# A change to a kernel

A Trainium2 kernel in raw Bass. Each change is traced through the code before it is run; then its result is given, and at the end why.

## The inputs

From the reference program:

~~~python
kernel_name = 'mk_xattn_ffn_d4_seqx_r4_e07c26'
~~~

The reference program's inputs, by name, type and shape:

~~~text
x: float32 [2, 1024, 256]
ctx_1024: float32 [2, 77, 256]
mask_BxSxS2_bk1: bool [2, 1024, 77]
mask_BxS2_bk0: bool [2, 77]
L0_xattn_Wq: float32 [16, 16, 64]
L0_xattn_bq: float32 [16, 64]
L0_xattn_Wk: float32 [16, 16, 64]
L0_xattn_bk: float32 [16, 64]
L0_xattn_Wv: float32 [16, 16, 64]
L0_xattn_bv: float32 [16, 64]
L0_xattn_Wo: float32 [256, 1024]
L0_xattn_bo: float32 [256]
L0_ffn_router_w: float32 [64, 256]
L0_ffn_w_gate: float32 [64, 256, 192]
L0_ffn_w_up: float32 [64, 256, 192]
L0_ffn_w_down: float32 [64, 192, 256]
L0_ffn_ws_gate_up: float32 [256, 384]
L0_ffn_ws_down: float32 [192, 256]
L1_xattn_Wq: float32 [256, 256]
L1_xattn_bq: float32 [256]
L1_xattn_Wk: float32 [256, 256]
L1_xattn_bk: float32 [256]
L1_xattn_Wv: float32 [256, 256]
L1_xattn_bv: float32 [256]
L1_xattn_Wo: float32 [256, 256]
L1_xattn_bo: float32 [256]
L1_ffn_wqkv: float32 [2, 256, 1536]
L1_ffn_q_scale: float32 [2, 64]
L1_ffn_k_scale: float32 [2, 64]
L1_ffn_wo: float32 [2, 512, 256]
L1_ffn_ln_g: float32 [2, 256]
L1_ffn_ln_b: float32 [2, 256]
L1_ffn_w1: float32 [2, 256, 1364]
L1_ffn_b1: float32 [2, 1364]
L1_ffn_w2: float32 [2, 682, 256]
L1_ffn_b2: float32 [2, 256]
L2_xattn_Wq: float32 [256, 256]
L2_xattn_bq: float32 [256]
L2_xattn_Wk: float32 [256, 256]
L2_xattn_bk: float32 [256]
L2_xattn_Wv: float32 [256, 256]
L2_xattn_bv: float32 [256]
L2_xattn_Wo: float32 [256, 256]
L2_xattn_bo: float32 [256]
L2_ffn_Wg: float32 [256, 8]
L2_ffn_W1: float32 [8, 256, 1024]
L2_ffn_b1: float32 [8, 1024]
L2_ffn_W2: float32 [8, 1024, 256]
L2_ffn_b2: float32 [8, 256]
L3_xattn_Wq: float32 [256, 1024]
L3_xattn_Wkv: float32 [256, 2048]
L3_xattn_Wo: float32 [1024, 256]
L3_xattn_bo: float32 [256]
L3_ffn_Wg: float32 [256, 8]
L3_ffn_bg: float32 [8]
L3_ffn_W1: float32 [8, 256, 1024]
L3_ffn_b1: float32 [8, 1024]
L3_ffn_W2: float32 [8, 1024, 256]
L3_ffn_b2: float32 [8, 256]
~~~

## The kernel

This version passes the check below. Parts that the changes do not touch are left out, as marked.

~~~python
from contextlib import ExitStack
import numpy as np
import concourse.bass as bass
from concourse import mybir
F32 = mybir.dt.float32
BF16 = mybir.dt.bfloat16
U8 = mybir.dt.uint8
U32 = mybir.dt.uint32
I32 = mybir.dt.int32
ALU = mybir.AluOpType
ACT = mybir.ActivationFunctionType
AX = mybir.AxisListType.X
P = 128
B, S, D = 2, 1024, 256
T = B * S // P
TB = S // P
# ... lines 17 to 22 left out
        self.sem, self.names, self.n = sem, names, len(names)
    def at(self, t, name):
        return (t + 2) * self.n + self.names.index(name) + 1
# ... lines 26 to 52 left out
class Scope:
    def __init__(self, k, ctx, name):
        self.k, self.nc, self.ctx, self.name = k, k.nc, ctx, name
    def sb(self, name, shape, dt=F32):
        return self.ctx.enter_context(self.nc.sbuf_tensor(f"{self.name}_{name}", shape, dt))
# ... lines 58 to 65 left out
    def lasting_sems(self, name, n=2):
        return [self.k.ctx.enter_context(self.nc.semaphore(f"{self.name}_{name}{u}")) for u in range(n)]
# ... lines 68 to 122 left out
        self.fold = nc.dram_tensor(f"{a.name}_dram_fold", (P, a.heads, B, DC, J), F32, kind="Internal").ap()
        self.vw = nc.dram_tensor(f"{a.name}_dram_vw", (B, a.hj, D), F32, kind="Internal").ap()
        self.row = nc.dram_tensor(f"{a.name}_dram_row", (self.nrow,), F32, kind="Internal").ap()
        self.parts = nc.dram_tensor(f"{a.name}_dram_parts", (3, self.nrow), BF16, kind="Internal").ap()
def fold_contexts(nc, k, s, block, jobs, direct=None):
# ... lines 128 to 136 left out
        rows = max(p for p in range(1, P + 1) if j.out.nrow % p == 0)
# ... lines 138 to 148 left out
    bo_in, row_in, split, parts_out = s.sem("boin"), s.sem("rowin"), s.sem("split"), s.sem("partsout")
# ... lines 150 to 184 left out
    def _(pe):
        slots, n_heads = 0, 0
        for j in tensors:
            a, n, w = j.a, j.n, j.w
            pe.wait_ge(j.loaded, 16 * 7)
            first = slots
# ... lines 191 to 200 left out
            for h in range(a.heads):
                ps, vps = a_ps[n_heads % 3], v_ps[n_heads % 3]
                pe.wait_ge(kv_done, first + a.parts[h][-1][0] + 1)
# ... lines 204 to 248 left out
    def _(dve):
        dve.wait_ge(row_in, 16 * len(tensors))
        for i, j in enumerate(tensors):
# ... lines 252 to 269 left out
class Ahead:
    def __init__(self, k, m, d):
        self.m, self.d = m, d
        self.ctx = ExitStack()
        s = Scope(k, self.ctx, m.name + "w")
        self.router_in, self.weights_in = s.lasting_sems("in")
# ... lines 276 to 284 stand in the diff
            self.top, self.pos = s.sb("top", [P, T, 8]), s.sb("pos", [P, T, m.top])
            self.rows = [s.sb(f"rows{i}", [P, PAYLOAD]) for i in range(6)]
            self.scattered = s.lasting_sems("scattered", len(self.rows))
            self.wgu = [s.sb(f"wgu{i}", [P, 2 * DC, 2 * m.hidden]) for i in range(4)]
            self.wgu_in = s.lasting_sems("wguin", len(self.wgu))
            self.xb = [s.sb(f"xb{i}", [P, 2, PAYLOAD]) for i in range(4)]
            self.x_in = s.lasting_sems("xin", len(self.xb))
# ... lines 292 to 296 left out
        if m is not M0:
# ... lines 298 to 300 left out
            self.owner = s.sb("owner", [1, m.ntiles], I32)
# ... lines 302 to 326 left out
def x_statistics(nc, k, block):
    s = Scope(k, k.ctx, "x")
    k.x_in, = s.lasting_sems("in", 1)
# ... lines 330 to 336 left out
def load_x(nc, k, block, after=None):
# ... lines 338 to 342 left out
def attention(nc, k, a, d):
    first = a.name not in k.folded
    local = k.local = Local(k, k.local_inputs) if a.name == "a1" and k.local_inputs else None
    ahead = None
    if a.name in k.experts_after:
        ahead = k.ahead = Ahead(k, *k.experts_after[a.name])
    with ExitStack() as ctx:
# ... lines 350 to 359 left out
        before, k.uncombined = k.uncombined, None
# ... lines 361 to 374 left out
        probs, probs_t = s.pair("probs", [P, a.hj]), s.pair("probst", [P, nch, P])
        mx, total, inv = s.pair("mx", [P, a.heads]), s.pair("total", [P, a.heads]), s.pair("inv", [P, a.heads])
        turned_ps, out_ps = s.bank("turned"), s.bank("out")
        score_ps = [s.bank(f"score{g}") for g in range(3)]
        pt_ps = [s.bank(f"pt{g}") for g in range(3)]
        quads = [range(q, min(q + 4, nch)) for q in range(0, nch, 4)]
        if a.mask:
# ... lines 382 to 386 left out
            ready = s.sem("maskready")
# ... lines 388 to 393 left out
        maxed = s.steps("maxed", *(f"g{g}" for g in range(ngr)))
        exped = s.steps("exped", *(f"g{g}" for g in range(ngr)))
        scaled = s.steps("scaled", "inv", "probs")
        p_turned = s.steps("pturned", *(f"q{q}" for q in range(len(quads))))
# ... lines 398 to 408 left out
        if before:
            K = 2
# ... lines 411 to 413 left out
            gathered = s.lasting_sems("gathered")
# ... lines 415 to 420 left out
        with nc.Block() as block:
            @block.sync
            def _(sp):
                if ahead:
                    ahead.load_router(sp)
                if before:
# ... lines 427 to 429 left out
                if not first:
                    sp.dma_start(fold[:, :, :, :, :], src.fold).then_inc(fold_in, 16)
                for c, (c0, rows) in enumerate(a.chunks):
# ... lines 433 to 435 left out
                if a.mask == "tokens":
                    for u in range(2):
                        sp.sem_inc(mask_in[u], 16)
                    def load(t, u):
                        sp.wait_ge(masking.sem, masking.at(t - 2, masking.names[-1]))
                        sp.dma_start(drop[u][:, :], d["mask"][bass.ts(t, P), :]).then_inc(mask_in[u], 16)
                    pipeline(sp, T, *later((0, load)))
# ... lines 443 to 450 stand in the diff
                            sp.dma_start(got[u][:, i, :], before.ahead.sums[i][bass.ds(t * P + 1, P), :]).then_inc(gathered[u], 16)
                    pipeline(sp, T, (0, load_sums))
                if local:
                    local.load_first(sp)
            @block.vector
            def _(dve):
                for st in (normed, masking, maxed, scaled, added):
                    dve.sem_inc(st.sem, 2 * st.n)
                if a.mask:
                    nc.vector.memset(masked[:, :], MASKED).then_inc(ready, 1)
                    dve.wait_ge(ready, 1)
                if a.mask == "keys":
                    dve.wait_ge(mask_in[0], 16)
                    nc.vector.tensor_scalar(factor[:, :, :], keys[:, :, :], 0.0, None, ALU.not_equal).then_inc(ready, 1)
                    nc.vector.tensor_scalar(addend[:, :, :], keys[:, :, :], 0.0, MASKED, ALU.is_equal, ALU.mult).then_inc(ready, 1)
                    dve.wait_ge(ready, 3)
                def index(t, u):
                    reuse(dve, gathered, t, u, K)
                    nc.vector.tensor_copy(slot[u][:, :], row(before.slots, t)).then_inc(indexed.sem, 1)
                def combine_before(t, u):
# ... lines 471 to 475 left out
                    else:
                        for i in range(K):
                            if i:
                                done("0")
                            nc.vector.scalar_tensor_tensor(row(k.x, t), got[u][:, i, :], before.weights[:, bass.ts(t, 1), i], row(k.x, t),
# ... lines 481 to 500 left out
                def mask_scores(t, u):
                    for g, (h0, h1) in enumerate(a.groups):
# ... lines 503 to 506 left out
                        nc.vector.copy_predicated(
                            score_ps[g][:, 0:(h1 - h0) * J].rearrange("p (h j) -> p h j", j=J),
                            drop[u][:, :].unsqueeze(1).broadcast_to([P, h1 - h0, J]),
                            masked[:, 0:(h1 - h0) * J].rearrange("p (h j) -> p h j", j=J)).then_inc(masking.sem, 1)
                def mask_keys(t, u):
                    ps = score_ps[0][:, 0:J]
                    dve.wait_ge(scored.sem, scored.at(t, "g0"))
                    nc.vector.tensor_tensor(ps, ps, row(factor, t // TB), ALU.mult).then_inc(masking.sem, 1)
                    dve.wait_ge(masking.sem, masking.at(t, "mul"))
                    nc.vector.tensor_tensor(ps, ps, row(addend, t // TB), ALU.add).then_inc(masking.sem, 1)
                def maxima(t, u):
                    dve.wait_ge(exped.sem, exped.at(t - 2, exped.names[-1]))
                    for g, (h0, h1) in enumerate(a.groups):
# ... lines 520 to 523 left out
                        nc.vector.tensor_reduce(mx[u][:, h0:h1], score_ps[g][:, 0:(h1 - h0) * J].rearrange("p (h j) -> p h j", j=J),
                                                AX, ALU.max, negate=True).then_inc(maxed.sem, 1)
# ... lines 526 to 588 left out
            if ahead:
                @block.gpsimd
                def _(pool):
# ... lines 592 to 595 left out
                    def gather(t, u):
# ... lines 597 to 600 left out
                        for i in range(K):
                            nc.gpsimd.indirect_dma_start(got[u][:, i, :], None, before.ybuf[:, :], bass.IndirectOffsetOnAxis(slot[u][:, i:i + 1], 0),
                                                         bounds_check=before.m.rows - 1, oob_is_err=False).then_inc(gathered[u], 16)
# ... lines 604 to 613 left out
            def _(act):
# ... lines 615 to 620 left out
                def exp(t, u):
                    act.wait_ge(p_turned.sem, p_turned.at(t - 2, p_turned.names[-1]))
                    for g, (h0, h1) in enumerate(a.groups):
                        act.wait_ge(maxed.sem, maxed.at(t, f"g{g}"))
# ... lines 625 to 628 left out
                def copy_p(t, u):
                    for q, cs in enumerate(quads):
                        act.wait_ge(p_turned.sem, p_turned.at(t, f"q{q}"))
# ... lines 632 to 656 left out
            def _(pe):
# ... lines 658 to 702 left out
                def turn_p(t, u):
                    pe.wait_ge(scaled.sem, scaled.at(t, "probs"))
                    for q, cs in enumerate(quads):
# ... lines 706 to 710 left out
                        last.then_inc(p_turned.sem, 1)
# ... lines 712 to 739 left out
        self.ntiles, self.act, self.group = ntiles, act, group
        self.rows = ntiles * tile
M0 = Experts("m0", 64, 8, 192, 128, P, 64, ACT.Silu, 4)
# ... lines 743 to 747 left out
SUM_ROWS = 2560
TOP_EPS = 1e-12
PROB_CHUNKS = [(c, min(P, 16 * J - c)) for c in range(0, 16 * J, P)]
HEADS_OF = [(c0 // J, (c0 + n - 1) // J + 1) for c0, n in PROB_CHUNKS]
HEAD_GROUPS = [(0, 6), (6, 12), (12, 16)]
QUADS = [range(0, 4), range(4, 8), range(8, 10)]
LH_OUT = 16 * 17
def low_rank_attention(nc, k, name, d):
    m, md = k.experts_after[name]
    E, K = m.e, m.top
    HJ = 16 * J
    ahead = k.ahead = Ahead(k, m, md)
    R = len(ahead.rows)
    with ExitStack() as ctx:
# ... lines 762 to 776 left out
        probs, probs_t = s.pair("probs", [P, HJ]), s.pair("probst", [P, len(PROB_CHUNKS), P])
        mx, inv, o, o_t = s.pair("mx", [P, 16]), s.pair("inv", [P, 16]), s.pair("o", [P, D]), s.pair("ot", [P, DC, P])
# ... lines 779 to 782 left out
        slotf, over = s.sb("slotf", [P, K]), s.sb("over", [P, K])
        shifted, exped_top, sum_top = s.pair("shifted", [P, K]), s.pair("expedtop", [P, K]), s.pair("sumtop", [P, 1])
# ... lines 785 to 790 left out
        score_ps = [s.bank(f"score{g}") for g in range(3)]
# ... lines 792 to 794 left out
        rows_made, rows_copied, wp_made, wp_copied, split, parts_in = (s.sem(n) for n in ("rowsmade", "rowscopied", "wpmade", "wpcopied", "split", "partsin"))
        parts_out = s.sem("partsout")
        k.x_in, = s.lasting_sems("xin", 1)
        scaled_k, rooted = s.sem("scaledk"), s.sem("rooted")
        normed, turned, copied, scored = s.sem("normed"), s.sem("turned"), s.sem("copied"), s.sem("scored")
        masking, maxed, exped = s.sem("masking"), s.sem("maxed"), s.sem("exped")
        p_turned, p_copied, valued, inverted, unloaded = s.sem("pturned"), s.sem("pcopied"), s.sem("valued"), s.sem("inverted"), s.sem("unloaded")
        o_turned, o_copied, y_made, added = s.sem("oturned"), s.sem("ocopied"), s.sem("ymade"), s.sem("added")
        restat, powered, renormed, returned, recopied = (s.sem(n) for n in ("restat", "powered", "renormed", "returned", "recopied"))
        routed, logged, ranked, summed, counted, picking, placed = (s.sem(n) for n in ("routed", "logged", "ranked", "summed", "counted", "picking", "placed"))
        shifting, softened, weighing = s.sem("shifting"), s.sem("softened"), s.sem("weighing")
        parts_dram = nc.dram_tensor(f"{name}_dram_parts", (3, 16, B * J), BF16, kind="Internal").ap()
        bo_dram = nc.dram_tensor(f"{name}_dram_bo", (3, D), BF16, kind="Internal").ap()
# ... lines 808 to 812 left out
        def heads(ps, h0, h1):
            return ps[:, 0:(h1 - h0) * J].rearrange("p (h j) -> p h j", j=J)
        with nc.Block() as block:
            @block.sync
            def _(sp):
# ... lines 818 to 839 left out
                sp.dma_start(bo3[:, :], bo_dram).then_inc(parts_in, 16)
                for q in range(len(ahead.wgu)):
                    ahead.load_gate_up(sp, q)
# ... lines 843 to 849 stand in the diff
                                 k.x[:, 2 * p:2 * p + 2, :]).then_inc(ahead.x_stored, 16)
            @block.gpsimd
            def _(pool):
# ... lines 853 to 855 left out
                for i, total in enumerate(ahead.sums):
                    for c in range(0 if i else SUM_ROWS // 512 - 1, SUM_ROWS // 512):
                        pool.dma_start(total[c * 512:(c + 1) * 512, :].rearrange("(p a) d -> p (a d)", p=P), k.zeros[:, 0:4 * D]).then_inc(ahead.sum_zeroed, 16)
# ... lines 859 to 866 left out
                def scatter(t):
                    pool.wait_ge(placed, t + 1)
                    pool.wait_ge(weighing, 2 * (t + 1))
                    for i in range(K):
                        nc.gpsimd.indirect_dma_start(k.slot_buffers[m.name][0][:, :], bass.IndirectOffsetOnAxis(ahead.slots[:, t, i:i + 1], 0),
                                                     ahead.rows[t % R][:, :], None,
                                                     bounds_check=m.rows - 1, oob_is_err=False).then_inc(ahead.scattered[t % R], 16)
# ... lines 874 to 879 left out
            def _(dve):
# ... lines 881 to 927 left out
                def mask(t, g):
                    h0, h1 = HEAD_GROUPS[g]
                    dve.wait_ge(scored, NG * t + g + 1)
                    nc.vector.copy_predicated(heads(score_ps[g], h0, h1), drop[:, t, :].unsqueeze(1).broadcast_to([P, h1 - h0, J]),
                                              masked[:, 0:(h1 - h0) * J].rearrange("p (h j) -> p h j", j=J)).then_inc(masking, 1)
                def maximum(t, g):
                    h0, h1 = HEAD_GROUPS[g]
# ... lines 935 to 937 left out
                    nc.vector.tensor_reduce(mx[t % 2][:, h0:h1], heads(score_ps[g], h0, h1), AX, ALU.max, negate=True).then_inc(maxed, 1)
# ... lines 939 to 972 left out
                def rank_shift(t):
# ... lines 974 to 976 left out
                    nc.vector.tensor_scalar(shifted[t % 2][:, :], ahead.top[:, t, 0:K], ahead.top[:, t, 0:1], None, ALU.subtract).then_inc(shifting, 1)
# ... lines 978 to 994 left out
                def rank_chosen(t):
# ... lines 996 to 998 left out
                    nc.vector.tensor_reduce(chosen[t % 2][:, :], onehot[t % 3][:, :, :].rearrange("p k e -> p e k"), AX, ALU.max).then_inc(ranked, 1)
                def rank_sum(t):
                    dve.wait_ge(ranked, 5 * t + 5)
                    if t >= 1:
                        dve.wait_ge(summed, t)
                    if t >= 2:
                        dve.wait_ge(counted, t - 1)
                    nc.vector.tensor_tensor(sofar[(t + 1) % 3][:, :], sofar[t % 3][:, :], chosen[t % 2][:, :], ALU.add).then_inc(summed, 1)
# ... lines 1007 to 1010 left out
                def place_pos(t):
                    dve.wait_ge(picking, 4 * t + 1)
                    nc.vector.tensor_reduce(ahead.pos[:, t, :], picked[:, :, :], AX, ALU.add).then_inc(picking, 1)
# ... lines 1014 to 1021 left out
                def at(t, body, *args):
                    if 0 <= t < T:
                        body(t, *args)
# ... lines 1025 to 1075 left out
            def _(act):
# ... lines 1077 to 1079 left out
                for i in range(8):
                    act.wait_ge(kt_made, i + 1)
                    nc.scalar.activation(kt[:, i, :], score_ps[i % 3][:, 0:B * J], ACT.Identity, bias=bks[:, i:i + 1], scale=1 / 8).then_inc(kt_copied, 1)
# ... lines 1083 to 1090 left out
                def exp(t):
                    if t >= 2:
                        act.wait_ge(p_turned, 3 * (t - 1))
                    for g, (h0, h1) in enumerate(HEAD_GROUPS):
                        act.wait_ge(maxed, NG * t + g + 1)
# ... lines 1096 to 1323 left out
def route(nc, k, m, d, r):
    shared = m is M0
    E, K, G = m.e, m.top, m.group
# ... lines 1327 to 1330 left out
    with ExitStack() as ctx:
        s = Scope(k, ctx, m.name + "r")
        lg, pr = r.ahead.logits, s.sb("pr", [P, G, E])
        mx, tot, inv = s.sb("mx", [P, G]), s.sb("tot", [P, G]), s.sb("inv", [P, G])
# ... lines 1335 to 1337 left out
        pos, over, kept, slotf = (s.sb(n, [P, G, K]) for n in ("pos", "over", "kept", "slotf"))
# ... lines 1339 to 1349 left out
        shifted, exped = s.steps("shifted", "max", "sub"), s.steps("exped")
# ... lines 1351 to 1356 left out
        with nc.Block() as block:
# ... lines 1358 to 1368 left out
            def _(pool):
# ... lines 1370 to 1372 left out
                def scatter(c, u):
                    pool.wait_ge(placed.sem, placed.at(c, "rows"))
                    stand_alone(pool, pool_waited)
                    for j in range(G):
                        for i in range(K):
                            nc.gpsimd.indirect_dma_start(r.xbuf[:, :], bass.IndirectOffsetOnAxis(slot[u][:, j, i:i + 1], 0), xs[u][:, j, :], None,
                                                         bounds_check=m.rows - 1, oob_is_err=False).then_inc(scattered[u], 16)
# ... lines 1380 to 1383 left out
            def _(dve):
# ... lines 1385 to 1388 left out
                def rank(c, u):
# ... lines 1390 to 1394 left out
                    nc.vector.tensor_tensor(lgc, lgc, mx[:, :].unsqueeze(2).broadcast_to([P, G, E]), ALU.subtract).then_inc(shifted.sem, 1)
                    dve.wait_ge(exped.sem, exped.at(c, "exped"))
                    nc.vector.tensor_reduce(tot[:, :], pr[:, :, :], AX, ALU.add).then_inc(ranked.sem, 1)
# ... lines 1398 to 1417 left out
                    nc.vector.tensor_reduce(mask[u][:, :, :], onehot[:, :, :, :].rearrange("p g k e -> p g e k"), AX, ALU.add).then_inc(ranked.sem, 1)
# ... lines 1419 to 1424 left out
                def place(c, u):
# ... lines 1426 to 1433 left out
                    nc.vector.tensor_reduce(pos[:, :, :].rearrange("p g k -> p (g k)"), picked[:, :, :, :].rearrange("p g k e -> p (g k) e"),
                                            AX, ALU.add).then_inc(placed.sem, 1)
                    nc.vector.tensor_reduce(tsum[:, :], top[:, :, 0:K], AX, ALU.add).then_inc(placed.sem, 1)
# ... lines 1437 to 1449 left out
                    if m.cap is None:
                        nc.vector.tensor_copy(r.idxf[:, bass.ts(c, G), :], idxf[:, :, :]).then_inc(placed.sem, 1)
                        nc.vector.tensor_copy(r.pos[:, bass.ts(c, G), :], pos[:, :, :]).then_inc(placed.sem, 2)
                    else:
# ... lines 1454 to 1460 left out
                        nc.vector.tensor_copy(r.slots[:, bass.ts(c, G), :], slot[u][:, :, :]).then_inc(placed.sem, 1)
                    nc.vector.tensor_tensor(r.weights[:, bass.ts(c, G), :], wk[:, :, :], kept[:, :, :], ALU.mult).then_inc(placed.sem, 1)
# ... lines 1463 to 1479 left out
            def _(act):
                for st in (exped, gated):
                    act.sem_inc(st.sem, 2 * st.n)
                def exp(c, u):
                    act.wait_ge(shifted.sem, shifted.at(c, "sub"))
                    act.wait_ge(ranked.sem, ranked.at(c - 1, "idx"))
                    nc.scalar.activation(pr[:, :, :], lg[:, bass.ts(c, G), :], ACT.Exp).then_inc(exped.sem, 1)
# ... lines 1487 to 1528 left out
def lay_out_slots(nc, k, m, r, pos_ps, scattered):
    E, K = m.e, m.top
    with ExitStack() as ctx:
# ... lines 1532 to 1540 left out
        with nc.Block() as block:
# ... lines 1542 to 1578 left out
            def _(pool):
                pool.wait_ge(r.zeroed, 16 * r.nzero)
                def scatter(t, u):
# ... lines 1582 to 1584 left out
                    for i in range(K):
                        nc.gpsimd.indirect_dma_start(r.xbuf[:, :], bass.IndirectOffsetOnAxis(slot[u][:, i:i + 1], 0), xs[u][:, :], None,
                                                     bounds_check=m.rows - 1, oob_is_err=False).then_inc(scattered[u], 16)
# ... lines 1588 to 1590 left out
def narrow_experts(nc, k, m, d, r):
    F = m.hidden
    REST = F - P
    npair = m.ntiles // 2
    NX, NG, ND = len(r.ahead.xb), len(r.ahead.wgu), 6
    with ExitStack() as ctx:
# ... lines 1597 to 1603 left out
        NY = 4
        y, dest, weight = ([s.sb(f"{n}{i}", [P, 2, *w], dt) for i in range(NY)] for n, w, dt in (("y", [D], F32), ("dest", [], U32), ("weight", [], F32)))
# ... lines 1606 to 1609 left out
        sums, summed = r.ahead.sums, r.ahead.summed
# ... lines 1611 to 1616 left out
        with nc.Block() as block:
            @block.sync
            def _(sp):
# ... lines 1620 to 1636 left out
                for q in range(NG, npair):
# ... lines 1638 to 1640 left out
            @block.gpsimd
            def _(pool):
                pool.wait_ge(r.ahead.x_stored, 16 * (T // 2))
# ... lines 1644 to 1653 stand in the diff
                    u = q % 2
                    pe.wait_ge(x_in[q % NX], 16 * (q // NX + 1))
                    if q >= 2:
                        pe.wait_ge(copied, q - 1)
                    for c in range(DC):
                        for i in range(2):
                            o = (2 * c + i) * P
                            last = nc.tensor.transpose(turned_ps[u][:, o:o + P], xb[q % NX][:, i, c * P:(c + 1) * P], k.ident[:, :])
# ... lines 1662 to 1693 left out
            def _(act):
# ... lines 1695 to 1706 left out
                for step in range(npair + 1):
                    if step < npair:
# ... lines 1709 to 1712 left out
            def _(dve):
# ... lines 1714 to 1729 left out
                                                   ALU.is_equal, ALU.mult).then_inc(finding, 1)
                def found_at(q):
                    rows = xb[q % NX]
# ... lines 1733 to 1739 stand in the diff
                    dve.wait_ge(y_made, q + 1)
                    dve.wait_ge(found, 2 * (q + 1))
                    for i in range(2):
                        last = nc.vector.tensor_scalar(y[q % NY][:, i, :], y_ps[q % 2][:, i * D:(i + 1) * D], weight[q % NY][:, i:i + 1], None, ALU.mult)
                    last.then_inc(y_copied, 1)
                for step in range(npair + 3):
                    if 2 <= step < npair + 2:
# ... lines 1747 to 1749 left out
                    if 2 <= step < npair + 2:
                        found_at(step - 2)
                    if 1 <= step <= npair:
# ... lines 1753 to 1758 left out
def wide_experts(nc, k, m, d, r):
    HC, R = m.hidden // P, m.tile
    with ExitStack() as ctx:
# ... lines 1762 to 1775 left out
        with nc.Block() as block:
            @block.sync
            def _(sp):
# ... lines 1779 to 1781 left out
                def load(t, u):
                    sp.wait_ge(turned.sem, turned.at(t - 2, "turned"))
                    sp.dma_start(xb[u][:, :], r.xbuf[bass.ts(t, R), :]).then_inc(x_in[u], 16)
                def store(t, u):
                    sp.wait_ge(y_added.sem, y_added.at(t, "yadded"))
                    sp.dma_start(r.ybuf[bass.ts(t, R), :], y[u][:, :]).then_inc(stored[u], 16)
                pipeline(sp, m.ntiles, (0, load), (3, store))
                for u in range(2):
                    sp.wait_ge(stored[u], 16 * (m.ntiles // 2 + 1))
# ... lines 1791 to 1838 left out
            def _(dve):
# ... lines 1840 to 1846 left out
                def copy_w1(t, u):
                    e = owner(dve, t)
                    dve.wait_ge(made.sem, made.at(t - 2, "1"))
                    nc.vector.tensor_copy(w1[u][:, :, :].rearrange("p c f -> p (c f)"),
                                          r.ahead.w1[:, bass.ts(e, 1), :, :].rearrange("p o c f -> p (o c f)")).then_inc(w1_copied.sem, 1)
                def add_b2(t, u):
# ... lines 1853 to 1855 left out
                    nc.vector.tensor_tensor(y[u][:, :], y_ps[u][0:R, 0:D], r.ahead.b2[0:R, bass.ts(e, 1), :].rearrange("p o m -> p (o m)"), ALU.add).then_inc(y_added.sem, 1)
                pipeline(dve, m.ntiles, (0, copy_w1), (0, copy_x), (3, add_b2))
def combine(nc, k, m, r, jobs):
    K = m.top
    G = 8 // K
    with ExitStack() as ctx:
# ... lines 1862 to 1865 left out
        cleared, gathered = s.sem("cleared"), s.lasting_sems("gathered")
        copied = s.steps("copied")
        added = s.steps("added", *(f"{i}" for i in range(K)), "stats")
        with nc.Block() as block:
            @block.gpsimd
            def _(pool):
                def gather(g, u):
                    pool.wait_ge(copied.sem, copied.at(g, "copied"))
                    stand_alone(pool, pool_waited)
                    for i in range(K):
                        pool.wait_ge(added.sem, added.at(g - 2, f"{i}"))
                        stand_alone(pool, pool_waited)
                        for j in range(G):
                            nc.gpsimd.indirect_dma_start(got[u][:, j, i, :], None, r.ybuf[:, :], bass.IndirectOffsetOnAxis(slot[u][:, j, i:i + 1], 0),
                                                         bounds_check=m.rows - 1, oob_is_err=False).then_inc(gathered[u], 16)
# ... lines 1881 to 1883 left out
            def _(dve):
# ... lines 1885 to 1888 left out
                def index(g, u):
                    reuse(dve, gathered, g, u, G * K)
                    nc.vector.tensor_copy(slot[u][:, :, :], r.slots[:, bass.ts(g, G), :]).then_inc(copied.sem, 1)
# ... lines 1892 to 1906 left out
            if m is M3:
                stored, = s.lasting_sems("stored", 1)
# ... lines 1909 to 1911 left out
                def _(sp):
                    def store(g, u):
                        sp.wait_ge(added.sem, added.at(g, f"{K - 1}"))
                        sp.dma_start(rows[:, bass.ts(g, G), :], k.x[:, bass.ts(g, G), :]).then_inc(stored, 16)
# ... lines 1916 to 1919 left out
def experts(nc, k, m, d):
    with ExitStack() as ctx:
# ... lines 1922 to 1924 left out
        r.ahead = k.ahead
        r.xbuf, r.zeroed, r.nzero, _ = k.slot_buffers[m.name]
        if m is not M0:
            r.ybuf = nc.dram_tensor(f"{m.name}_ybuf", (m.rows, D), F32, kind="Internal").ap()
        r.iota, r.before, r.ones = k.iota, k.before, k.ones
# ... lines 1930 to 1950 left out
        if m is M0:
# ... lines 1952 to 1958 left out
LH, LD = 8, 64
# ... lines 1960 to 1966 left out
SHUT = -1e24
SCORE_BANKS = [(0, 2), (1, 3), (4, 6), (5, 7)]
# ... lines 1969 to 1974 left out
class Local:
    def __init__(self, k, d):
        self.d = d
        self.ctx = ExitStack()
# ... lines 1979 to 1985 stand in the diff
        self.w1, self.w2 = s.sb("w1", [P, DC, 2 * WHOLE + 1, P]), s.sb("w2", [P, WHOLE + 1, D])
        self.gain, self.offset, self.b1 = s.sb("gain", [P, DC]), s.sb("offset", [P, DC]), s.sb("b1", [P, 2 * WHOLE + 1])
        self.shut_in, = s.lasting_sems("shutin", 1)
        self.tables_in, self.attention_in, self.forward_in = s.lasting_sems("tablesin"), s.lasting_sems("attentionin"), s.lasting_sems("forwardin")
    def load_tables(self, sp, l):
        d = self.d
        for i, n in enumerate(("cosq", "sinq", "cosk", "sink")):
            sp.dma_start(self.tables[i][:, :, :], d[n].rearrange("(w p) e -> p w e", p=P)).then_inc(self.tables_in[l], 16)
        for i, n in enumerate(("qs", "qs_turned", "ks", "ks_turned")):
# ... lines 1995 to 1999 left out
        sem, d = self.forward_in[l], self.d
# ... lines 2001 to 2005 left out
        sp.dma_start(self.b1[:, :], d["b1"][l]).then_inc(sem, 16)
        sp.dma_start(self.w2[REST:REST + 1, WHOLE, :], d["b2"][l:l + 1]).then_inc(sem, 16)
# ... lines 2008 to 2014 stand in the diff
        half, y = D // 2, self.y[1]
        sp.dma_start(self.shifted[:, t, 0:half], y[:, t, 0:half]).then_inc(sem, 16)
        sp.dma_start(self.shifted[1:P, t, half:D], y[0:P - 1, t, half:D]).then_inc(sem, 16)
        if t % TB:
            sp.dma_start(self.shifted[0:1, t, half:D], y[P - 1:P, t - 1, half:D]).then_inc(sem, 16)
    def shifts(self, g):
        return sum(2 + (t % TB > 0) for t in range(4 * g, 4 * g + 4))
def local_attention(nc, k, d, l, lo, shifted_in):
    y_in, y_out = lo.y
    with ExitStack() as ctx:
        s = Scope(k, ctx, f"la{l}")
        wqkv, wo, tables = lo.wqkv, lo.wo, lo.tables
# ... lines 2027 to 2032 left out
        mx, nb, total, inv = s.pair("mx", [P, LH]), s.pair("nb", [P, LH]), s.pair("total", [P, LH]), s.pair("inv", [P, LH])
        probs, probs_t = s.pair("probs", [P, LH, 2 * P]), s.pair("probst", [P, LH, 2, P])
        spread = s.sb("spread", [P, LH, LD])
        o, o_t = s.pair("o", [P, 4, P]), s.pair("ot", [P, 4, P])
        score_ps = [s.bank(f"score{j}") for j in range(4)]
        q_ps, k_ps, v_ps, c_ps = s.bank("q"), s.bank("k"), s.bank("v"), s.bank("c")
        ready = s.sem("ready")
# ... lines 2040 to 2047 left out
        maxed = s.steps("maxed", *(f"{w}{j}" for j in range(4) for w in ("max", "bias")))
        exped = s.steps("exped", *"0123")
        p_turned, p_copied = s.steps("pturned", *"0123"), s.steps("pcopied", *"0123")
        mixed, inverted, spreading, inv_turned = s.steps("mixed"), s.steps("inverted"), s.steps("spreading"), s.steps("invturned")
        o_copied, o_scaled, made, added = s.steps("ocopied"), s.steps("oscaled"), s.steps("made"), s.steps("added")
        with nc.Block() as block:
            @block.sync
            def _(sp):
                if l == 1:
                    lo.load_forward(sp, 1)
                for t in range(T):
                    sp.wait_ge(added.sem, added.at(t, "added"))
                    lo.shift(sp, t, shifted_in[t // 4])
# ... lines 2061 to 2075 left out
            def _(dve):
                for st in (normed, roped, maxed, inverted, o_scaled, added):
# ... lines 2078 to 2083 left out
                norm(1)
                nc.vector.memset(h_t[:, 1, 0:1], 0.0).then_inc(ready, 1)
                nc.vector.memset(h_t[:, 1, S + 1:S + 2], 0.0).then_inc(ready, 1)
# ... lines 2087 to 2103 stand in the diff
                def rope(t):
                    u = t % 2
                    def done(name):
# ... lines 2107 to 2122 left out
                    for i, n in enumerate("qk"):
# ... lines 2124 to 2126 left out
                        nc.vector.tensor_reduce(ss[u][:, i * LH:(i + 1) * LH], squares[:, i, :].rearrange("p (h e) -> p h e", h=LH),
                                                AX, ALU.add).then_inc(roped.sem, 1)
# ... lines 2129 to 2135 left out
                    keys = qk[:, 1, :].rearrange("p (h e) -> p h e", h=LH)
                    nc.vector.tensor_tensor(keys, keys, inv_norm[u][:, LH:2 * LH].unsqueeze(2).broadcast_to([P, LH, LD]),
                                            ALU.mult).then_inc(roped.sem, 1)
# ... lines 2139 to 2147 stand in the diff
                def invert(t):
                    dve.wait_ge(exped.sem, exped.at(t, "3"))
                    dve.wait_ge(spreading.sem, spreading.at(t - 2, "spreading"))
# ... lines 2151 to 2168 left out
            def _(act):
                for st in (copied, squared, qk_copied, v_copied, exped, p_copied, o_copied):
                    act.sem_inc(st.sem, 2 * st.n)
                act.wait_ge(ready, 2)
                def copy_h(t):
                    act.wait_ge(turned.sem, turned.at(t, "turned"))
                    c0 = 1 + t * P + t // TB
# ... lines 2176 to 2187 left out
                def exp(t):
                    u = t % 2
                    act.wait_ge(p_turned.sem, p_turned.at(t - 2, "3"))
                    act.wait_ge(inverted.sem, inverted.at(t - 2, "inverted"))
# ... lines 2192 to 2198 stand in the diff
                def square(t):
                    for i, (n, ps) in enumerate((("q", q_ps), ("k", k_ps))):
                        act.wait_ge(projected.sem, projected.at(t, n))
                        act.wait_ge(roped.sem, roped.at(t, "qsin1") if i == 0 else roped.at(t - 1, "ssk"))
                        nc.scalar.activation(squares[:, i, :], ps[:, :], ACT.Square).then_inc(squared.sem, 1)
                def copy_p(t):
                    u = t % 2
                    act.wait_ge(mixed.sem, mixed.at(t - 2, "mixed"))
                    for j, (h0, h1) in enumerate(SCORE_BANKS):
                        act.wait_ge(p_turned.sem, p_turned.at(t, f"{j}"))
                        nc.scalar.copy(probs_t[u][:, h0:h1 + 1:2, :, :].rearrange("p h w n -> p h (w n)"),
                                       score_ps[j][:, :].rearrange("p (h n) -> p h n", h=2)).then_inc(p_copied.sem, 1)
# ... lines 2211 to 2214 left out
                every_step(T, (2, copy_o), (1, copy_qk), (0, copy_h), (1, exp), (0, square), (0, copy_v), (1, copy_p))
            @block.tensor
            def _(pe):
# ... lines 2218 to 2224 stand in the diff
                    pe.wait_ge(o_copied.sem, o_copied.at(t - 2, "ocopied"))
                    pe.wait_ge(copied.sem, copied.at(t - 1, "copied"))
                    for c in range(DC):
                        last = nc.tensor.transpose(c_ps[:, c * P:(c + 1) * P], y_in[:, t, c * P:(c + 1) * P], k.ident[:, :])
                    last.then_inc(turned.sem, 1)
                def project(t):
                    pe.wait_ge(copied.sem, copied.at(t, "copied"))
                    c0 = 1 + t * P + t // TB
                    for i, ps in enumerate((q_ps, k_ps, v_ps)):
# ... lines 2234 to 2241 left out
                def turn_qk(t):
                    for i, ps in enumerate((q_ps, k_ps)):
                        pe.wait_ge(roped.sem, roped.at(t, "ssk" if i == 0 else "knorm"))
                        pe.wait_ge(squared.sem, squared.at(t, "qk"[i]))
                        for c in range(4):
                            last = nc.tensor.transpose(ps[:, c * P:(c + 1) * P], qk[:, i, c * P:(c + 1) * P], k.ident[:, :])
# ... lines 2248 to 2258 stand in the diff
                            for w, kt in enumerate((k_t[1 - u], k_t[u])):
                                for j in (j0, j0 + 1):
                                    hh = SCORE_BANKS[j][i]
# ... lines 2262 to 2268 stand in the diff
                    for j, pair in enumerate(SCORE_BANKS):
                        pe.wait_ge(exped.sem, exped.at(t, f"{j}"))
                        for i, hh in enumerate(pair):
                            for w in range(2):
                                c0 = i * 2 * P + w * P
                                last = nc.tensor.transpose(score_ps[j][:, c0:c0 + P], probs[t % 2][:, hh, w * P:(w + 1) * P], k.ident[:, :])
                        last.then_inc(p_turned.sem, 1)
                def mix(t):
# ... lines 2277 to 2280 left out
                    for c in range(4):
                        if c % 2 == 0:
                            pe.wait_ge(p_copied.sem, p_copied.at(t, f"{c + 1}"))
                        for w in range(2):
                            for hh in (2 * c, 2 * c + 1):
                                p0 = LD * (hh % 2)
                                last = nc.tensor.matmul(c_ps[p0:p0 + LD, c * P:(c + 1) * P], v[(t - 1 + w) % 3][:, hh * LD:(hh + 1) * LD],
                                                        probs_t[u][:, hh, w, :], start=w == 0, stop=w == 1, skip_group_check=True)
                    last.then_inc(mixed.sem, 1)
                def turn_inv(t):
# ... lines 2291 to 2293 left out
                    for c in range(4):
                        last = nc.tensor.transpose(v_ps[:, c * P:(c + 1) * P], spread[:, 2 * c:2 * c + 2, :].rearrange("p h e -> p (h e)"), k.ident[:, :])
# ... lines 2296 to 2302 left out
def local_feed_forward(nc, k, d, l, lo, shifted_in):
    y_out, y_in = lo.y
    with ExitStack() as ctx:
# ... lines 2306 to 2320 left out
        with nc.Block() as block:
# ... lines 2322 to 2333 left out
            def _(dve):
                for st in (normed, zed, hidden, added):
                    dve.sem_inc(st.sem, 2 * st.n)
                def stats(t):
# ... lines 2338 to 2340 left out
                    if t % 4 == 0:
                        dve.wait_ge(shifted_in[t // 4], 16 * lo.shifts(t // 4))
# ... lines 2343 to 2391 left out
            def _(act):
                for st in (copied, gated):
                    act.sem_inc(st.sem, 2 * st.n)
                act.wait_ge(lo.forward_in[l], 16 * lo.forward_n)
# ... lines 2396 to 2420 left out
            def _(pe):
# ... lines 2422 to 2454 left out
                pe.wait_ge(lo.forward_in[l], 16 * lo.forward_n)
# ... lines 2456 to 2465 left out
def local_layers(nc, k, d):
    norm_scales(nc, k)
    lo = k.local
    sems = Scope(k, k.ctx, "lo")
    shifted_in = [sems.sems(f"shifted{l}", 4) for l in range(2)]
    for l in range(2):
        local_attention(nc, k, d, l, lo, shifted_in[l])
        local_feed_forward(nc, k, d, l, lo, shifted_in[l])
    lo.ctx.close()
def local_tables():
    f = np.float32
    half = np.arange(0, LD, 2, dtype=f)
    inv_freq = (f(1.0) / f(10000.0) ** (half / f(LD))).astype(f)
    t = np.arange(S, dtype=f)
    freqs = (t[:, None] * inv_freq[None, :]).astype(f)
    freqs = np.concatenate([freqs, freqs], axis=-1)
# ... lines 2482 to 2484 left out
    scale = np.concatenate([scale, scale], axis=-1)
    sign = np.where(np.arange(LD) < LD // 2, f(-1), f(1))[None, :]
    cos, sin = np.cos(freqs), np.sin(freqs)
# ... lines 2488 to 2494 stand in the diff
    with ExitStack() as ctx:
        k = Shared()
# ... lines 2497 to 2503 left out
        k.ident = s.sb("ident", [P, P])
# ... lines 2505 to 2507 left out
        k.iota, k.before, k.ones = s.sb("iota", [P, 64]), s.sb("before", [P, P]), s.sb("ones", [P, P])
# ... lines 2509 to 2513 left out
        stored, = s.lasting_sems("stored", 1)
        k.slot_buffers, zeroed = {}, s.lasting_sems("zeroed", 3)
        for m, sem in zip((M0, M2, M3), zeroed):
            if stages is None or m.name in stages:
                k.slot_buffers[m.name] = (nc.dram_tensor(f"{m.name}_xbuf", (m.rows, PAYLOAD if m is M0 else D), F32, kind="Internal").ap(),
                                          sem, m.rows // (4 * m.tile), m.tile)
        with nc.Block() as block:
            @block.sync
            def _(sp):
                sp.dma_start(k.ident[:, :], d["ident"]).then_inc(loaded, 16)
                sp.dma_start(k.ctx_t[:, :, :], d["ctx_t"].rearrange("(c p) n -> p c n", p=P)).then_inc(loaded, 16)
                sp.dma_start(k.iota[:, :], d["iota"]).then_inc(loaded, 16)
                sp.dma_start(k.before[:, :], d["before"]).then_inc(loaded, 16)
# ... lines 2527 to 2584 left out
    for c, (c0, rows) in enumerate(PROB_CHUNKS):
# ... lines 2586 to 2608 left out
def lay_out(i):
    a1, a2, a3 = ATTENTIONS
    o = {
# ... lines 2612 to 2614 left out
        "iota": np.tile(np.arange(64, dtype=np.float32), (P, 1)),
        "before": np.triu(np.ones((P, P), np.float32), 1),
        "token": 1 + np.arange(T * P, dtype=np.float32).reshape(T, P).T,
        "spare": np.tile(1 + T * P + np.arange(P, dtype=np.float32)[:, None], (1, 2)),
# ... lines 2619 to 2678 left out
~~~

## The check

Each version is built for the chip and then run in the instruction-level simulator with its race detector on. The run must end, and the outputs must be finite and agree with the reference within bounds. A version can fail by a data race, a semaphore race, a deadlock, NaN or inf, wrong values, a read of memory that it has not written, or a refusal by the build. The simulator fills memory that was never written with NaN and refuses most reads of bytes that still belong to an earlier tile.

## Change 1, to the kernel above

~~~diff
--- before.py
+++ after.py
@@ -276,9 +276,9 @@
         self.router_n = 1
         self.early = ExitStack()
         if m is M0:
-            self.sums = [k.nc.dram_tensor(f"{m.name}_sum{i}", (SUM_ROWS, D), F32, kind="Internal").ap() for i in range(2)]
+            self.sums = [k.nc.dram_tensor(f"{m.name}_sum{i}", (SUM_ROWS, D), F32, kind="Internal").ap() for i in range(4)]
             self.sum_zeroed, self.x_stored = s.lasting_sems("sumready")
-            self.summed = s.lasting_sems("summed")
+            self.summed, (self.sums_joined,) = s.lasting_sems("summed", 4), s.lasting_sems("sumsjoined", 1)
             s = Scope(k, self.early, m.name + "w")
             self.slots = s.sb("slots", [P, T, m.top], U32)
             self.xn_t = s.sb("xnall", [P, DC, T * P])
@@ -443,8 +443,7 @@
                 if a.mask == "keys":
                     sp.dma_start(keys[:, :, :], d["mask"].partition_broadcast(P)).then_inc(mask_in[0], 16)
                 if summing:
-                    for i in range(2):
-                        sp.wait_ge(before.ahead.summed[i], 16 * (M0.ntiles // 2))
+                    sp.wait_ge(before.ahead.sums_joined, 32)
                     def load_sums(t, u):
                         sp.wait_ge(combined.sem, combined.at(t - 2, "x"))
                         for i in range(2):
@@ -843,7 +842,7 @@
                 ahead.wait_scattered(sp)
                 for q in range(len(ahead.xb)):
                     ahead.load_rows(sp, q)
-                sp.wait_ge(ahead.sum_zeroed, 96)
+                sp.wait_ge(ahead.sum_zeroed, 16 * 16)
                 for p in range(T // 2):
                     sp.wait_ge(shared_added, p + 1)
                     sp.dma_start(ahead.sums[0][1 + 2 * p * P:1 + 2 * (p + 1) * P, :].rearrange("(t p) d -> p t d", p=P),
@@ -1644,10 +1643,15 @@
                 for q in range(npair):
                     pool.wait_ge(y_copied, q + 1)
                     for i in range(2):
-                        if q >= 1:
-                            pool.wait_ge(summed[i], 16 * q)
-                        nc.gpsimd.indirect_dma_start(sums[i][:, :], bass.IndirectOffsetOnAxis(dest[q % NY][:, i:i + 1], 0), y[q % NY][:, i, :], None,
-                                                     bounds_check=SUM_ROWS - 1, oob_is_err=True, compute_op=ALU.add).then_inc(summed[i], 16)
+                        j = 2 * (q % 2) + i
+                        if q >= 2:
+                            pool.wait_ge(summed[j], 16 * (q // 2))
+                        nc.gpsimd.indirect_dma_start(sums[j][:, :], bass.IndirectOffsetOnAxis(dest[q % NY][:, i:i + 1], 0), y[q % NY][:, i, :], None,
+                                                     bounds_check=SUM_ROWS - 1, oob_is_err=True, compute_op=ALU.add).then_inc(summed[j], 16)
+                for i in range(2):
+                    for j in (i, i + 2):
+                        pool.wait_ge(summed[j], 16 * (npair // 2))
+                    pool.dma_start(sums[i][1:1 + T * P, :], sums[i + 2][1:1 + T * P, :], accum_op=ALU.add).then_inc(r.ahead.sums_joined, 16)
             @block.tensor
             def _(pe):
                 def turn(q):
@@ -1733,7 +1737,7 @@
                     dve.wait_ge(finding, q + 1)
                     if q >= NY:
                         for i in range(2):
-                            dve.wait_ge(summed[i], 16 * (q - NY + 1))
+                            dve.wait_ge(summed[2 * (q % 2) + i], 16 * ((q - NY) // 2 + 1))
                     nc.vector.tensor_reduce(weight[q % NY][:, :], picked[:, :, :], AX, ALU.add).then_inc(found, 1)
                     nc.vector.tensor_tensor(dest[q % NY][:, :], spot[:, :], rows[:, :, TOKEN].rearrange("p i o -> p (i o)"), ALU.add).then_inc(found, 1)
                 def copy_y(q):
@@ -1979,7 +1983,7 @@
         s = Scope(k, self.ctx, "lo")
         self.y = s.pair("y", [P, T, D])
         self.shifted = s.sb("shifted", [P, T, D])
-        self.shut, self.ident16 = s.sb("shut", [P, 2, 4 * P], BF16), s.sb("ident16", [P, P], BF16)
+        self.shut = s.sb("shut", [P, 2, 2 * P])
         self.tables = [s.sb(n, [P, TB, LD]) for n in ("cosq", "sinq", "cosk", "sink")]
         self.scales = s.sb("scales", [P, 2, 4, LD])
         self.wqkv, self.wo = s.sb("wqkv", [P, DC, 3 * INNER]), s.sb("wo", [P, INNER // P, D])
@@ -2008,7 +2012,7 @@
     forward_n = 7
     def load_first(self, sp):
         self.load_attention(sp, 0)
-        sp.dma_start(self.shifted[:, 0:2 * 2, :], self.d["shut"].rearrange("p a (c n) -> p (a c) n", n=D)).then_inc(self.shut_in, 16)
+        sp.dma_start(self.shut[:, :, :], self.d["shut"]).then_inc(self.shut_in, 16)
         self.load_tables(sp, 0)
         self.load_forward(sp, 0)
     def shift(self, sp, t, sem):
@@ -2087,17 +2091,14 @@
                 nc.vector.memset(k_t[1][:, :, :], 0.0).then_inc(ready, 1)
                 nc.vector.memset(v[2][:, :], 0.0).then_inc(ready, 1)
                 if l == 0:
-                    nc.vector.tensor_copy(lo.ident16[:, :], k.ident[:, :]).then_inc(ready, 1)
                     dve.wait_ge(lo.shut_in, 16)
-                    nc.vector.tensor_copy(lo.shut[:, :, :].rearrange("p a (c n) -> p (a c) n", n=D), lo.shifted[:, 0:4, :]).then_inc(ready, 1)
-                    dve.wait_ge(ready, 6)
                     for b in range(B):
                         nc.vector.memset(lo.shifted[0:1, b * TB, D // 2:D], 0.0).then_inc(ready, 1)
                 dve.wait_ge(lo.tables_in[l], 16 * 8)
                 for i in range(4):
                     nc.vector.tensor_tensor(tables[i][:, :, :], tables[i][:, :, :],
                                             lo.scales[:, l, i, :].unsqueeze(1).broadcast_to([P, TB, LD]), ALU.mult).then_inc(ready, 1)
-                dve.wait_ge(ready, 8 + (4 if l == 0 else 0))
+                dve.wait_ge(ready, 8 + (2 if l == 0 else 0))
                 def table(i, t, half=None):
                     e0, e1 = (0, LD) if half is None else (half * 32, half * 32 + 32)
                     return tables[i][:, t % TB:t % TB + 1, e0:e1].broadcast_to([P, LH, e1 - e0])
@@ -2139,9 +2140,13 @@
                 def maxima(t):
                     u = t % 2
                     dve.wait_ge(exped.sem, exped.at(t - 2, "3"))
+                    dve.wait_ge(p_turned.sem, p_turned.at(t - 2, "3"))
                     for j, (h0, h1) in enumerate(SCORE_BANKS):
                         dve.wait_ge(scored.sem, scored.at(t, f"{j}"))
-                        nc.vector.tensor_reduce(mx[u][:, h0:h1 + 1:2], score_ps[j][:, :].rearrange("p (h e) -> p h e", h=2), AX, ALU.max).then_inc(maxed.sem, 1)
+                        for i, hh in enumerate((h0, h1)):
+                            last = nc.vector.tensor_tensor_reduce(probs[u][:, hh, :], score_ps[j][:, i * 2 * P:(i + 1) * 2 * P], lo.shut[:, int(t % TB == 0), :],
+                                                                  1.0, SHUT, ALU.add, ALU.max, accum_out=mx[u][:, hh:hh + 1])
+                        last.then_inc(maxed.sem, 1)
                         dve.wait_ge(maxed.sem, maxed.at(t, f"max{j}"))
                         nc.vector.scalar_tensor_tensor(nb[u][:, h0:h1 + 1:2], mx[u][:, h0:h1 + 1:2], -1.0, inv_norm[u][:, h0:h1 + 1:2],
                                                        ALU.mult, ALU.mult).then_inc(maxed.sem, 1)
@@ -2192,7 +2197,7 @@
                     for j, pair in enumerate(SCORE_BANKS):
                         act.wait_ge(maxed.sem, maxed.at(t, f"bias{j}"))
                         for i, hh in enumerate(pair):
-                            last = nc.scalar.activation(probs[u][:, hh, :], score_ps[j][:, i * 2 * P:(i + 1) * 2 * P], ACT.Exp,
+                            last = nc.scalar.activation(probs[u][:, hh, :], probs[u][:, hh, :], ACT.Exp,
                                                         bias=nb[u][:, hh:hh + 1], scale=inv_norm[u][:, hh:hh + 1],
                                                         accum_out=total[u][:, hh:hh + 1])
                         last.then_inc(exped.sem, 1)
@@ -2218,7 +2223,7 @@
                 for st in (turned, projected, qk_turned, scored, p_turned, mixed, inv_turned, made):
                     pe.sem_inc(st.sem, 2 * st.n)
                 pe.wait_ge(lo.attention_in[l], 32)
-                pe.wait_ge(ready, 8 + (4 if l == 0 else 0))
+                pe.wait_ge(ready, 8 + (2 if l == 0 else 0))
                 def turn(t):
                     if l == 0:
                         pe.wait_ge(normed.sem, normed.at(t, "normed"))
@@ -2248,11 +2253,8 @@
                         last.then_inc(qk_turned.sem, 1)
                 def score(t):
                     u = t % 2
-                    first = int(t % TB == 0)
                     for j in range(4):
                         pe.wait_ge(p_copied.sem, p_copied.at(t - 1, f"{j}"))
-                        nc.tensor.matmul(score_ps[j][:, :], lo.ident16[:, :], lo.shut[:, first, :],
-                                         start=True, stop=False, skip_group_check=True)
                     pe.wait_ge(qk_copied.sem, qk_copied.at(t, "k"))
                     for j0 in (0, 2):
                         for i in range(2):
@@ -2262,7 +2264,7 @@
                                     p0 = LD * (hh % 2)
                                     c0 = i * 2 * P + w * P
                                     last = nc.tensor.matmul(score_ps[j][:, c0:c0 + P], q_t[p0:p0 + LD, hh // 2, :], kt[p0:p0 + LD, hh // 2, :],
-                                                            start=False, stop=True, skip_group_check=True)
+                                                            start=True, stop=True, skip_group_check=True)
                                     if i == 1 and w == 1:
                                         last.then_inc(scored.sem, 1)
                 def turn_p(t):
@@ -2488,7 +2490,7 @@
     i, j = np.arange(P)[:, None], np.arange(P)[None, :]
     before, here = np.where(i > j, SHUT, 0.0), np.where(i < j, SHUT, 0.0)
     usual, first = np.concatenate([before, here], axis=1), np.concatenate([np.full((P, P), SHUT), here], axis=1)
-    shut = np.stack([np.tile(usual, 2), np.tile(first, 2)], axis=1)
+    shut = np.stack([usual, first], axis=1)
     return {"cosq": f(8) * cos * scale, "sinq": f(8) * sin * scale * sign, "cosk": cos / scale, "sink": sin / scale * sign,
             "shut": shut.astype(f)}
 def program(nc, d, out, stages=None):
~~~

### Trace

1. The hunks in order.
- `Ahead`: `sums` goes from 2 to 4 DRAM tensors, `summed` from 2 to 4 semaphores, and `sums_joined` is new.
- Attention sync queue: waits `sums_joined` at 32 instead of two `summed` waits.
- Low-rank sync queue: the `sum_zeroed` wait goes from 96 to 256.
- Narrow experts, gpsimd: scatters rotate over four sums, then two accumulating DRAM-to-DRAM DMAs join them.
- `found_at`: its reuse wait now names `summed[2 * (q % 2) + i]`.
- `Local`: `shut` becomes fp32 [P, 2, 256] and `ident16` goes; `load_first` loads `shut` directly.
- Local setup: two copies and a wait are removed; `ready` ends at 8+2 on DVE and PE.
- `maxima`: `tensor_tensor_reduce` from PSUM plus `shut` into `probs`, with a new `p_turned` wait.
- `exp`: reads `probs` in place. `score`: the mask matmul is dropped and start=True is used. The host table is [P, 2, 256].

2. Zeroing count. The loop is `for c in range(0 if i else SUM_ROWS // 512 - 1, SUM_ROWS // 512)` with 2560/512 = 5. i=0 gives one DMA and i=1,2,3 give five each, 16 in all, so 256. The old 1+5 = 6 gave 96, which agrees. Sums 2 and 3 are therefore zeroed over all 2560 rows. Sum 0 has rows 2048..2559 zeroed and rows 1..2048 stored from x after the 256 wait. Can a scatter come ahead of the zeroing? Its queue begins with `pool.wait_ge(r.ahead.x_stored, 16 * (T // 2))`, and those stores are issued only after the 256 wait, so no.

3. Scatter order, npair = 64/2 = 32. q=0 uses j=0,1 and q=1 uses j=2,3, without waits. q=2, j=0 waits 16: q=0's increment. q=3, j=2 waits 16. q=17, j=2 waits 16*8; earlier odd q are 1..15, eight of them. q=31 waits 240, fifteen earlier. Each tensor has at most one accumulate in flight. The Trainium skill (DMA: Bandwidth & Descriptors) warns that a write landing inside an accumulate is lost, and that repeated destinations in one DMA lose additions. The first is closed by `if q >= 2: pool.wait_ge(summed[j], 16 * (q // 2))`. For the second, one column's empty slots go to `spare`, 2049+p, distinct per partition, and each column is still its own DMA.

4. Buffer reuse. `found_at(q)` overwrites `dest[q % 4]`, last read by scatter q-4 of the same parity. That scatter's increment is number (q-4)//2+1 on j. q=4 waits 16 on `summed[0]` and `[1]`; q=5 waits 16 on `[2]` and `[3]`; q=31 waits 16*14, and q=27 is the fourteenth odd q. `copy_y` writes `y` after `found` at 2*(q+1), so it inherits the wait. Scatter q-4 needs `y_copied` at q-3, made at step q-1, before `found_at(q)` at step q+2. No cycle arises.

5. Join. Each i waits `summed[i]` and `summed[i+2]` at 16*16 = 256, sixteen scatters each. Only then does the pool queue add `sums[i+2][1:2049]` into `sums[i][1:2049]`. Accumulation during DMA belongs to the GpSimd queue, and this is that queue; both sides are DRAM fp32. The two joins touch different tensors. Both increment `sums_joined`, total 32, and the only printed wait is for the full 32, so an early fill cannot satisfy it. The readers take `bass.ds(t * P + 1, P)`: t=0 rows 1..128, t=15 rows 1921..2048, all within the join. Does the source descriptor load overflow the ring? 2048 rows of 1 KiB over 16 engines is about 128 each if rows are kept. How the builder cuts a contiguous accumulating copy is not shown; this stays a residual risk.

6. Semaphores: three more lasting ones. Names `summed0..3` and `sumsjoined0` do not clash with each other. The total against the 256 on the core, of which some are reserved, cannot be formed.

7. `Local` space: `shut` was 2*512*2 = 2048 B and is 2*256*4 = 2048 B; `ident16` frees 256 B. The host stack gives [P, 2, 256] fp32, matching the destination. The first read of `shut` is in DVE's `maxima`, after `dve.wait_ge(lo.shut_in, 16)`. Layer 1 reads the same long-lived tile later on the same engine.

8. `ready`. Two `h_t` memsets, `k_t[1]` and `v[2]` make 4; layer 0 adds two `shifted` memsets and then four table multiplies: 10. Layer 1: 8. Both waits fit. ACT's `ready` 2 still means the two `h_t` memsets. The removed wait at 6 protected `shifted` after a copy read it; that read no longer exists, and neither does the DMA that filled it. Shift DMAs at t%TB==0 skip row 0's upper half, which the memsets write.

9. `score`. Four start=True matmuls go into one bank at c0 = 0, 128, 256, 384. Does a later start spoil an earlier block? By the Trainium skill's PSUM page, `first_mm` clears bits, not data, and every block is one finished matmul, so nothing accumulates afterwards. All 512 columns are covered. Row tiles: banks hold heads (0,2), (1,3), (4,6), (5,7), so one bank always has one p0, 0 or 64. No bank receives two row tiles here.

10. `maxima`. in0 is PSUM [P,256], in1 is SBUF [P,256], out is SBUF [P,256]: one PSUM tensor input, all fp32, starting at partition 0. Head hh at index i matches `score`'s c0. t=0 and t=8 take plane 1, whose first half is all SHUT; others take plane 0. Score plus -1e24 stays finite and exp gives 0; the diagonal is open, so the maximum is real. The seed SHUT lies below every open score. The increment sits on the second of two in-order DVE instructions, and `nb` waits `max{j}` before reading `mx`.

11. `probs` lifetime. DVE writes `probs[u]` at t. Earlier users at t-2 are ACT's exp, covered by `exped.at(t - 2, "3")`, and PE's transposes, covered by the new `p_turned.at(t - 2, "3")`. At t=0 that is 0*4+3+1 = 4, against an initial 8. Could the new wait deadlock? `maxima(t)` already needs `scored(t)`; PE's score waits `p_copied.at(t - 1, ...)`, which follows `p_turned` of t-1. The new wait asks for less. ACT reads `probs` after `bias{j}`, which DVE issues after both reduces and the `max{j}` wait; in and out are the identical range, element for element.

12. Bank reuse. PE transposes into `score_ps[j]` after `exped` j, which follows DVE's read of that bank. PE's next `score` follows `p_copied`. While DVE reads bank 0, PE may write banks 1 to 3, a different bank each. No collision appears.

13. Weighing. The riskiest new access is DVE writing `probs` that PE transposed two trips earlier, closed by `dve.wait_ge(p_turned.sem, p_turned.at(t - 2, "3"))`. What remains is acceptance of the accumulating DRAM copy, the reduce operands and the semaphore total, none contradicted by a printed line. The forecast is that the version should pass.

Verdict before the run: it passes the check (chance of passing: 84 in 100).

### Result

The version was refused by the build.

~~~text
AssertionError: dma_start(accum_op=add): each DMA descriptor would accumulate 16384 source elements, over the DGE compute engine's limit of 2048 (NEURON_ISA_TPB_DMA_MAX_CCE_ELEMENT); on TRN2 such a descriptor aborts, hangs or returns wrong sums. Pass max_dma_last_dim=8192 (bytes) or smaller to split the rows.
  line 2562, in <lambda>: STAGES.append(("m0", lambda nc, k, d: experts(nc, k, M0, d)))
  line 1947, in experts: narrow_experts(nc, k, m, d, r)
  line 1640, in narrow_experts: @block.gpsimd
  line 1654, in _: pool.dma_start(sums[i][1:1 + T * P, :], sums[i + 2][1:1 + T * P, :], accum_op=ALU.add).then_inc(r.ahead.sums_joined, 16)
~~~

## Trying a fix

The build refuses the join `pool.dma_start(sums[i][1:1 + T * P, :], sums[i + 2][1:1 + T * P, :], accum_op=ALU.add)`, which the change added. Each side is 2048 whole rows of 256 fp32, one contiguous run of 524288 elements. The message's 16384 elements are 65536 bytes, so a descriptor follows neither rows nor the accumulate limit: 32 such pieces make up the run, each eight times the 2048 allowed. Step 5 reckoned with one descriptor per row and left the cutting open as a ring risk; it did not find this limit. The repair must cap each descriptor at 2048 fp32, or 8192 bytes, at the join itself. The scatters move separate rows of 256 elements, and the other printed copies of sums do not accumulate, so neither needs a cap.

~~~diff
--- before.py
+++ after.py
@@ -1652,5 +1652,6 @@
                     for j in (i, i + 2):
                         pool.wait_ge(summed[j], 16 * (npair // 2))
-                    pool.dma_start(sums[i][1:1 + T * P, :], sums[i + 2][1:1 + T * P, :], accum_op=ALU.add).then_inc(r.ahead.sums_joined, 16)
+                    pool.dma_start(sums[i][1:1 + T * P, :], sums[i + 2][1:1 + T * P, :], accum_op=ALU.add,
+                                   max_dma_last_dim=8192).then_inc(r.ahead.sums_joined, 16)
             @block.tensor
             def _(pe):
~~~

At 8192 bytes a descriptor holds exactly 2048 fp32, and 524288 elements divide into 256 equal pieces, so the named limit is met without a remainder. The addresses, the two 256 waits and the joined count of 32 stay the same. More descriptors are a small ring load. The larger risk is a fault hidden until now: the new `tensor_tensor_reduce` in the local attention, or the semaphore total. Passing is likely. Chance of passing: 82 in 100.

The patched version passed the check.

The run confirms that a bound of 8192 bytes on the join lets the version build and pass; the patched version was not run on a chip. The patch cures the fault for the check: the accumulating copies themselves are cut smaller, while their rows, waits and increments stay. It gives up no overlap and no part of the change. The forecast's 256 equal pieces and "small ring load" are reckonings that no message shows.

## Why change 1 failed

The deciding rule stands in the build's message. The Trainium skill (DMA: Bandwidth & Descriptors) agrees with it: the CCE, the unit that adds inside a DMA, has a maximum element count on trn2. Before the change the printed accumulates into `sums` were the indirect scatters alone, which move separate rows well below that maximum, so no bound had to be named.

On a chip. The build refuses this version, so no program exists and nothing reaches a chip.

The trace in hindsight. Step 5 went wrong. It asked whether "the source descriptor load" would overflow the ring and counted descriptors per engine "if rows are kept". It never asked how many elements one accumulating descriptor may carry. Separate rows would have been legal, but nothing printed supported that they stay apart, and the call named no bound on its pieces.

Step 5 left the cut as "a residual risk" on the right line. Step 13 then ranked DVE's write of `probs` as riskiest and said of the open points "none contradicted by a printed line". That is no support for them: the skill page's maximum had not been set against the call. Step 4 places the `y` copy at step q-1; the line that calls `copy_y` is left out, so that trip number is inferred. The recounted semaphore values in steps 2, 3, 4, 8 and 11 hold.

To carry over. When a change adds a DMA that accumulates, as `accum_op` does here, multiply out the contiguous run on both sides and compare the elements per descriptor with the 2048-element limit. A tensor's row length does not bound the descriptor when whole rows are contiguous, so look for an explicit bound such as `max_dma_last_dim`.
